# Transformer layer: normalisation, windowed attention with convolution, shared and routed expert feed-forward

A Trainium2 kernel in raw Bass, and a series of changes to it. Each change is traced through the code, then its result is given.

The kernel runs one program per engine and orders them with explicit semaphores. ACT and DVE normalise the tokens; PE, ACT and DVE then run twelve units of the shared expert, while DVE advances two generators, `routing` and `attention`, in small pulls between its other work. `routing` computes a row for every token and expert pair, SP and ACT zero the padding rows, and Pool scatters the token rows into `xs_dram`. A loop over `NT` tiles then loads rows through `xg`, applies the expert of each tile, and stores to `y_dram`, while attention, its transposes and its projection fill the gaps. On DVE, `do` raises `step` and `settle()` waits until every `do` issued so far has finished.

## The inputs

The reference program's inputs, by name, type and shape:

~~~text
L0_attn_x: float32 [2, 1024, 256]
L0_attn_qkv_w: float32 [16, 48]
L0_attn_conv_w0: float32 [8, 1, 3, 3]
L0_attn_conv_b0: float32 [8]
L0_attn_conv_w1: float32 [8, 1, 3, 3]
L0_attn_conv_b1: float32 [8]
L0_attn_proj_w: float32 [16, 16]
L0_attn_proj_b: float32 [16]
L0_attn_ln_w: float32 [16]
L0_attn_ln_b: float32 [16]
L0_ffn_gate_weight: float32 [16, 256]
L0_ffn_e_score_correction_bias: float32 [16]
L0_ffn_gate_proj: float32 [16, 176, 256]
L0_ffn_up_proj: float32 [16, 176, 256]
L0_ffn_down_proj: float32 [16, 256, 176]
L0_ffn_shared_gate_w: float32 [352, 256]
L0_ffn_shared_up_w: float32 [352, 256]
L0_ffn_shared_down_w: float32 [256, 352]
~~~

## The kernel

This version passes the check below. Parts that the changes do not touch are left out, as marked.

~~~python
from contextlib import ExitStack
import concourse.bass as bass
from concourse import mybir
F32 = mybir.dt.float32
F32R = mybir.dt.float32r
I32 = mybir.dt.int32
ALU = mybir.AluOpType
ACT = mybir.ActivationFunctionType
AX = mybir.AxisListType
P = 128
B = 2
ROWS = 1024
H = 256
KT = H // P
T = B * ROWS
C = 16
TOK = H // C
WIN = 8
HD = C // 2
NE = 16
TOP = 6
I = 176
HALF = I // 2
SI = 2 * I
NBLK = 4
BT = T // NBLK
TILES = BT // P
SHARED = -(-SI // P)
UNITS = SHARED * NBLK
UP = 2 * KT * P
WTILE = UP + H
LN_EPS = 1e-5
COMBO = 3 * HD * P
NT = T * TOP // P + NE - 1
RT = NT + 1
KEEP = 8
WHOLE_TILES = 4096 - P
REC = KT * 2 * I + 2 * H
XW = H + NE
RING = 7
LEAD = 4
LANES = 6
FLIGHT_AHEAD, FLIGHT = 2, 3
PAIRS = 22
PACED = 40
YRING = 4
WINDOW_OPS = (41, 41, 41, 41)
AHEAD = 11
SENT_BY = 32
MARKS = (5, 9, 12, 14, 15, 16)
PARTS = 7
READY = {0: MARKS[0] * TOP, MARKS[0] * TOP - NE + 1: MARKS[1] * TOP, MARKS[1] * TOP - NE + 1: TOK * TOP}
DONE = {first: min(mark * TOP + NE - 1, NT) for first, mark in zip((0,) + MARKS[1:], MARKS[1:])}
C_QKV, C_PROJ, C_GATE = 0, 3 * C, 4 * C
C_ROW = C_GATE + KT * NE
R_BIAS, R_LNW, R_LNB, R_PB, R_CW, R_CB = 0, NE, NE + C, NE + 2 * C, NE + 3 * C, NE + 3 * C + 6 * HD
CONSTS = C_ROW + R_CB + 1
WARM_UP, KEEP_WARM = 22, 10
VISITS = C // 2
SHARED_NORMS = range(4, VISITS)
LTS = 4
ROWS_AT = 6
QKV_JOBS = B * WIN * 2
EARLY_JOBS = QKV_JOBS // 2
FIRST_JOBS = 6
JOBS_BEHIND = (0, 2, 3, 4, 5)
LO_POOL = 1
SILS = 3
ROUTE_PLAN = {-1: 23, 0: 1, 1: 1, 2: 8, 3: 1, 4: 12}
HEADS_PLAN = {7: 1, 8: 2, 9: 2, 10: 1, 11: 1}
TAIL = NE - 2
XCHUNKS = ((0, 4), (4, 10), (10, 16))
OUT_CHUNKS = ((0, 4), (4, 8), (8, 12), (12, 15), (15, 16))
ATTX_AT = {40: ((0, 0),), 41: ((0, 1),), 42: ((0, 2),), 43: ((0, 3),), 44: ((1, 0),), 45: ((1, 1),), 46: ((1, 2),), 47: ((1, 3),),
           65: ((2, 0),), 66: ((2, 1),), 67: ((2, 2),), 68: ((2, 3),), 84: ((3, 0), (3, 1)), 85: ((3, 2), (3, 3))}
TRANSPOSES_AT = {50: (0,), 51: (1,), 52: (2,), 53: (3,), 54: (4,), 55: (5,), 56: (6,), 57: (7,),
                 87: (8, 9), 88: (10, 11), 89: (12, 13), 90: (14, 15)}
XN_AT = 87
XN_OUT_AT = 32
FULL = T * TOP // P
PADS_AT = 2
PROJECTIONS_AT = {91 + j: (j,) for j in range(8)}
PROJECTION_WEIGHTS_AT = range(85, 89)
NORM_AT = 100
GROUPS = ((0, 3), (3, 6), (6, 9), (9, 12), (12, 14), (14, 15), (15, 16))
WIDE = 3
FETCHES = tuple((first, last, k) for first, last in GROUPS for k in range(TOP))
FEW, PLACES = 4, 7
ADD_AT = {}
for _n in range(24):
    ADD_AT.setdefault(76 + 14 * _n // 9, []).append(_n)
def place_of(n):
    return n % FEW if n < 2 * FEW else n % PLACES
def before_at(n):
    return next((m for m in range(n - 1, -1, -1) if place_of(m) == place_of(n)), None)
def fetched(n):
    return sum(last - first for first, last, _ in (FETCHES[m] for m in range(n + 1) if place_of(m) == place_of(n)))
def quota_until(t):
    return min(sum(WINDOW_OPS) - AHEAD, 7 * min(t, SENT_BY) // 4 + (19 * max(t - SENT_BY, 0) + 9) // 10)
def attention_quota(t):
    return quota_until(t + 1) - quota_until(t)
def late_jobs(s):
    if s not in JOBS_BEHIND:
        return (), (), ()
    n = FIRST_JOBS + 2 * JOBS_BEHIND.index(s)
    return (n,), (), (n + 1,)
def on_vector(n):
    return n >= EARLY_JOBS and n % 4 == 3
def job(n):
    if n < EARLY_JOBS:
        return 0, n // 2, n % 2
    return 1, n % WIN, (n - EARLY_JOBS) // WIN
class Tally:
    def __init__(self):
        self.n = 0
    def add(self, k=1):
        self.n += k
    def value(self):
        return self.n
def build(nc, x, wall, wexp, consts, out):
    ctx = ExitStack()
    with ctx:
        cursor = [16512]
        def at(name, shape, dt=F32, offset=None):
            size = 4
            for n in shape[1:]:
# ... lines 127 to 131 left out
        def sem(name):
            return ctx.enter_context(nc.semaphore(name))
        xn_dram = nc.dram_tensor("xn_dram", [T, H], F32).ap()
        xs_dram = nc.dram_tensor("xs_dram", [(NT + 1) * P, XW], F32).ap()
        y_dram = nc.dram_tensor("y_dram", [NT * P, H], F32).ap()
# ... lines 137 to 209 left out
        guA = [ctx.enter_context(nc.psum_tensor(f"gate{i}", [P, BT], F32)) for i in range(2)]
        guB = [ctx.enter_context(nc.psum_tensor(f"up{i}", [P, BT], F32)) for i in range(2)]
        ps_y = ctx.enter_context(nc.psum_tensor("ps_y", [P, TILES * H], F32))
        misc = [ctx.enter_context(nc.psum_tensor(f"misc{i}", [P, 512], F32)) for i in range(2)]
# ... lines 214 to 225 left out
        proj_ok, gw_ok, blk_ok, tp, hi_ok, lo_ok = sem("proj_ok"), sem("gw_ok"), sem("blk_ok"), sem("tp"), sem("hi_ok"), sem("lo_ok")
        lt_ps, lt_sb, both_ok, logit_ps, sig_ok = sem("lt_ps"), sem("lt_sb"), sem("both_ok"), sem("logit_ps"), sem("sig_ok")
        qkv_ps, qkv_ok, qkv_odd = sem("qkv_ps"), sem("qkv_ok"), sem("qkv_odd")
        tables, tri_ok, sel_ok, prefix_ps, ediag_ok, erow_ps, rows_ok = (
            sem("tables"), sem("tri_ok"), sem("sel_ok"), sem("prefix_ps"), sem("ediag_ok"), sem("erow_ps"), sem("rows_ok"))
        slots_ok, weights_ok, norm_ok = sem("slots_ok"), sem("weights_ok"), sem("norm_ok")
        wsplit_hi, wsplit_lo = sem("wsplit_hi"), sem("wsplit_lo")
        g_ps, u_ps, sil_ok, m_ok, ihi_ok, ilo_ok, ilo_dve = (
            sem("g_ps"), sem("u_ps"), sem("sil_ok"), sem("m_ok"), sem("ihi_ok"), sem("ilo_ok"), sem("ilo_dve"))
        d_ok, y_ok = sem("d_ok"), sem("y_ok")
        first_ps, second_ps, xt_sb, gate_ok, mid_ok, it_sb, y_sb = (
            sem("first_ps"), sem("second_ps"), sem("xt_sb"), sem("gate_ok"), sem("mid_ok"), sem("it_sb"), sem("y_sb"))
        step, sub_ok, exp_ok, att_ok, attx_ok = sem("step"), sem("sub_ok"), sem("exp_ok"), sem("att_ok"), sem("attx_ok")
        at_ps, at_sb, z_ps, z_sb, sq_ok = sem("at_ps"), sem("at_sb"), sem("z_ps"), sem("z_sb"), sem("sq_ok")
        var_ok, dev_ok = sem("var_ok"), sem("dev_ok")
        row = cst[:, C_ROW:CONSTS]
        begins = sc[:, 0:5 * (PARTS + 1) * NE].rearrange("p (n e) -> p n e", n=5)
        seg = sc[:, HD * P - TOK * NE:]
        begins_left = sc[:, 5 * (PARTS + 1) * NE:HD * P - TOK * NE]
        xw = xrow[:, :].rearrange("p (c w) -> p c w", w=XW)
        attT = qkv[:, 0:4096].rearrange("p (m h r) -> p m h r", h=2, m=16)
        Z = qkv[:, 4096:8192]
        xn2 = qkv[:, 8192:12288]
        SC, VAL, PAIR, GS, GR, BEAT, EIGHT, SUM, ONE, TWO = 0, 256, 512, 896, 960, 1024, 1280, 1408, 1536, 1792
        MORE, SAME, COUNT = 512, 768, 1024
        prodf = prod[:, :, :].rearrange("p a b -> p (a b)")
        def area(a, n):
            return prodf[:, a:a + n]
        def ce(a):
            return area(a, 256).rearrange("p (c e) -> p c e", e=NE)
        def lane_runs():
            return [(slice(32 * a + b, 32 * a + 32, 2), b, slice(a, 64, 4)) for a in range(4) for b in range(B)]
        def by_lane(table, b, r):
            return table[ROWS * b:ROWS * (b + 1), :].rearrange("(c r) w -> r c w", c=C)[r]
        places = [gat[:, i, :] for i in range(FEW - 1)] + [spare[:, :], sc[:, 0:WIDE * H]] + [prod[:, i, H:H + WIDE * H] for i in range(2)]
        def bank(n):
            return (misc[1][:, :], ps_y[:, 0:2 * H], ps_y[:, 2 * H:4 * H])[n % 3]
        def normed(engine, n):
            both = sum(m in SHARED_NORMS for m in range(n + 1))
            engine.wait_ge(xn_ok, 2 * (n + 1) - both)
            if n in SHARED_NORMS:
                engine.wait_ge(xn_odd, both)
        def lt_bank(n):
            return (guA[0], guA[1], guB[0], guB[1])[n % LTS][0:2 * NE, 0:2 * P]
# ... lines 270 to 281 left out
        def rounds(t, later):
            return t + later + 3
        def landed(engine, lanes, n):
            for i, lane in enumerate(lanes):
                if len(range(i, n, LANES)):
                    engine.wait_ge(lane, 16 * len(range(i, n, LANES)))
        def zero_tiles(engine, t0, t1, done):
            engine.dma_start(xs_dram[t0 * P:t1 * P, :].rearrange("(t p) w -> p t w", p=P),
                             zrow[:, :].unsqueeze(1).to_broadcast([P, t1 - t0, XW])).then_inc(done, 16)
        def zero_pads(engine, queue, quads):
            engine.wait_ge(pads_ok, 1)
            engine.wait_ge(tail_zeros, 16)
            regs = [engine.alloc_register(f"pad_at{quads[0]}_{i}") for i in range(4)]
            for e in quads:
                queue.load(regs, pad_row[0:1, e:e + 4])
                for reg in regs:
                    row0 = queue.snap(reg, min_val=0, max_val=NT * P)
                    engine.dma_start(xs_dram[bass.ds(row0, P), :], zrow[:, :]).then_inc(pad_zeros, 16)
        def zeros_left(engine):
            engine.wait_ge(tail_zeros, 16)
            engine.wait_ge(pad_zeros, 16 * NE)
        def load_x(engine, n, b_of):
            c0, c1 = XCHUNKS[n]
            for run, b, r in lane_runs():
                if b == b_of:
                    engine.dma_start(yacc[run, c0 * H:c1 * H].rearrange("p (c w) -> p c w", w=H),
                                     x[b].rearrange("(c r) w -> r c w", c=C)[r, c0:c1, :]).then_inc(x_in[n], 16)
        def store_out(engine, i, b, done):
            c0, c1 = OUT_CHUNKS[i]
            engine.wait_ge(norm_ok, (c1 - 1) // TILES + 1)
            engine.wait_ge(added, TOP * sum(first < c1 for first, _ in GROUPS))
            for run, b_of, r in lane_runs():
                if b_of == b:
                    engine.dma_start(out[b].rearrange("(c r) w -> r c w", c=C)[r, c0:c1, :],
                                     yacc[run, c0 * H:c1 * H].rearrange("p (c w) -> p c w", w=H)).then_inc(done, 16)
        block = ctx.enter_context(nc.Block())
        @block.sync
        def _(sp):
            for n in range(len(XCHUNKS)):
                load_x(sp, n, 0)
                if n == 1:
                    sp.dma_start(cst[:, :], consts).then_inc(cst_in, 16)
            for m in range(SHARED):
                sp.dma_start(raw[:, m, :], wall[m]).then_inc(raw_in[m], 16)
            sp.wait_ge(zeros, 1)
            zero_tiles(sp, FULL, NT + 1, tail_zeros)
            for e in range(TAIL):
                sp.dma_start(wrec[:, e * REC:(e + 1) * REC], wexp[:, e * REC:(e + 1) * REC]).then_inc(w_in, 16)
            zero_pads(sp, nc.sync, range(0, NE // 2, 4))
            sp.wait_ge(d_ok, UNITS)
            sp.wait_ge(erow_ps, 1)
            sp.wait_ge(rows_ok, 2)
            sp.wait_ge(weights_ok, 1)
            sp.wait_ge(m_ok, UNITS)
            sp.dma_start(wrec[:, TAIL * REC:], wexp[:, TAIL * REC:]).then_inc(tail_in, 16)
            sp.wait_ge(qkv_ps, QKV_JOBS - WIN)
            def load_tile(t):
                if t in READY:
                    landed(sp, sent, READY[t])
                if t >= RING:
                    sp.wait_ge(mid_ok, t - RING + 1)
                sp.dma_start(xg[:, t % RING, :], xs_dram[t * P:(t + 1) * P, :]).then_inc(xg_in[t % RING], 16)
            def store_tile(t):
                sp.wait_ge(y_sb, t + 1)
                sp.dma_start(y_dram[t * P:(t + 1) * P, :], y_s[:, t % YRING, :]).then_inc(put[t % YRING], 16)
            for t in range(LEAD):
                load_tile(t)
            for t in range(NT + 3):
# ... lines 350 to 353 left out
                if t - XN_OUT_AT in range(2 * 4):
                    run, b, r = lane_runs()[t - XN_OUT_AT]
                    sp.dma_start(by_lane(xn_dram, b, r), xw[run, :, 0:H]).then_inc(xn_out, 16)
                if XN_AT <= t < XN_AT + 2 * 4:
                    sp.wait_ge(attx_ok, 16)
                    sp.wait_ge(xn_out, 16 * 8)
                    run, b, r = lane_runs()[t - XN_AT]
                    sp.dma_start(xn2[run, :], xn_dram[ROWS * b:ROWS * (b + 1), :].rearrange("(k m) w -> k (m w)", m=TOK)[r]
                                 ).then_inc(xn_in, 16)
            for i in range(len(OUT_CHUNKS)):
                store_out(sp, i, 0, out_sp)
            sp.wait_ge(out_sp, 16 * 4 * len(OUT_CHUNKS))
            for i in range(YRING):
                sp.wait_ge(put[i], 16 * len(range(i, NT, YRING)))
        @block.gpsimd
        def _(pool):
            nc.gpsimd.memset(ident[:, :], 0.0).then_inc(gen, 1)
            nc.gpsimd.memset(mask8[:, :], 1.0).then_inc(gen, 1)
            nc.gpsimd.memset(expo[:, :], -0.5).then_inc(gen, 1)
            nc.gpsimd.memset(zrow[:, :], 0.0).then_inc(zeros, 1)
            pool.wait_ge(gen, 3)
            nc.gpsimd.affine_select(out=ident[:, :], in_=ident[:, :], compare_op=ALU.not_equal, fill=1.0, base=0,
                                    pattern=[[-1, P]], channel_multiplier=1).then_inc(masks, 1)
            nc.gpsimd.affine_select(out=mask8[:, :], in_=mask8[:, :], compare_op=ALU.is_ge, fill=0.0, base=0,
                                    pattern=[[-C, WIN]], channel_multiplier=1).then_inc(gen, 1)
            pool.wait_ge(gen, 4)
            nc.gpsimd.affine_select(out=mask8[:, :], in_=mask8[:, :], compare_op=ALU.is_ge, fill=0.0, base=C - 1,
                                    pattern=[[C, WIN]], channel_multiplier=-1).then_inc(masks, 1)
            def power(q):
                c0, c1 = XCHUNKS[q]
                pool.wait_ge(stat, q + 1)
                nc.gpsimd.tensor_tensor(rstd[:, c0:c1], mv[:, c0:c1, 1], expo[:, 0:c1 - c0], ALU.pow).then_inc(rstd_ok, 1)
                pool.wait_ge(rstd_ok, q + 1)
                nc.gpsimd.tensor_tensor(mv[:, c0:c1, 0], mv[:, c0:c1, 0], rstd[:, c0:c1], ALU.mult).then_inc(shift_ok, 1)
            def split_lo(m):
                pool.wait_ge(wsplit_hi, m + 1)
                nc.gpsimd.tensor_tensor(w_lo[:, m, :], raw[:, m, :], w_hi[:, m, :].bitcast(F32), ALU.subtract
                                        ).then_inc(wsplit_lo, 1)
            def split_hi(m):
                pool.wait_ge(raw_in[m], 16)
                nc.gpsimd.tensor_copy(w_hi[:, m, :], raw[:, m, :]).then_inc(wsplit_hi, 1)
            def lo(u):
                pool.wait_ge(ihi_ok, u + 1)
                nc.gpsimd.tensor_tensor(in_lo[:, u % SILS, :], sil[:, u % SILS, :], in_hi[:, u % 2, :].bitcast(F32), ALU.subtract
                                        ).then_inc(ilo_ok, 1)
            nc.gpsimd.memset(prod[:, 1, 0:P], 1.0).then_inc(gen, 1)
            nc.gpsimd.memset(seg[:, :], 1.0).then_inc(gen, 1)
            nc.gpsimd.iota(lane_f[:, :], [[0, 1]], base=0, channel_multiplier=P,
                           allow_small_or_imprecise_dtypes=True).then_inc(tables, 1)
            pool.wait_ge(gen, 6)
            nc.gpsimd.affine_select(out=prod[:, 1, P:2 * P], in_=prod[:, 1, 0:P], compare_op=ALU.is_ge, fill=0.0, base=-1,
                                    pattern=[[1, P]], channel_multiplier=-1).then_inc(tables, 1)
            nc.gpsimd.memset(seg[:, :].rearrange("p (c e) -> p c e", e=NE)[:, :, 0:1], 0.0).then_inc(tables, 1)
            for q in range(len(XCHUNKS)):
                power(q)
            split_lo(0)
            for m in range(1, SHARED):
                split_hi(m)
                split_lo(m)
            for u in range(LO_POOL):
                lo(u)
            pool.wait_ge(pad_zeros, 16 * NE)
            normed(pool, VISITS - 1)
            pool.wait_ge(weights_ok, 1)
            for n in range(TOK * TOP):
                c, k = divmod(n, TOP)
                if n % (4 * TOP) == 0:
                    pool.wait_ge(slots_ok, c // 4 + 1)
                landed_one = n - (FLIGHT_AHEAD if n < PAIRS else FLIGHT)
                if landed_one >= 0:
                    pool.wait_ge(sent[landed_one % LANES], 16 * (landed_one // LANES + 1))
                if (n - PACED) * 3 // 5 > 0:
                    pool.wait_ge(mid_ok, (n - PACED) * 3 // 5)
                o = c * KEEP + k
                nc.gpsimd.indirect_dma_start(xs_dram[0:DONE[max(d for d in DONE if d <= c)] * P, :],
                                             bass.IndirectOffsetOnAxis(slot_i[:, o:o + 1], 0), xw[:, c, :], None
                                             ).then_inc(sent[n % LANES], 16)
            def stored(c):
                for i in range(YRING):
                    pool.wait_ge(put[i], 16 * len(range(i, DONE[c], YRING)))
            for n, (first, last, k) in enumerate(FETCHES):
                if k == 0 and first in DONE:
                    stored(first)
                if before_at(n) is not None:
                    pool.wait_ge(added, before_at(n) + 1)
                elif n >= FEW:
                    pool.wait_ge(att_ok, 2 * B)
                for c in range(first, last):
                    o, there = c * KEEP + k, (c - first) * H
# ... lines 443 to 446 left out
        def _(act):
            def split_hi(m):
                act.wait_ge(raw_in[m], 16)
                nc.scalar.activation(w_hi[:, m, :], raw[:, m, :], ACT.Copy).then_inc(wsplit_hi, 1)
            def norm(n):
                act.wait_ge(shift_ok, [q for q in range(len(XCHUNKS)) if XCHUNKS[q][0] <= 2 * n][-1] + 1)
                for c in (2 * n,) if n in SHARED_NORMS else (2 * n, 2 * n + 1):
                    nc.scalar.activation(xw[:, c, 0:H], yacc[:, c * H:(c + 1) * H], ACT.Identity, bias=mv[:, c, 0:1],
                                         scale=rstd[:, c:c + 1]).then_inc(xn_ok, 1)
            def high(n):
                act.wait_ge(tp, n + 1)
                nc.scalar.activation(xT_hi[:, :, 2 * n * P:(2 * n + 2) * P].rearrange("p k (c l) -> p c k l", c=2),
                                     bank(n).rearrange("p (c k l) -> p c k l", c=2, k=KT), ACT.Copy).then_inc(hi_ok, 1)
            def logits_out(n):
                act.wait_ge(lt_ps, n + 1)
                if n >= LTS:
                    act.wait_ge(logit_ps, n - LTS + 1)
                nc.scalar.activation(lt[:, n % LTS, :], lt_bank(n), ACT.Copy).then_inc(lt_sb, 1)
            def qkv_store(n):
                bt, i, jh = job(n)
                act.wait_ge(qkv_ps, n + 1)
                src = job_bank(n)[:, 0:3 * C * WIN].rearrange("p (t r d j) -> p r t d j", t=3, r=2, j=WIN)
                for br in range(2):
                    last = nc.scalar.activation(qkv_home(bt, i, jh, br), src[:, br], ACT.Copy)
                last.then_inc(qkv_ok, 1)
            def exponentials(b):
                act.wait_ge(sub_ok, b + 1)
                nc.scalar.activation(sc[:, :], sc[:, :], ACT.Exp, scale=HD ** -0.5).then_inc(exp_ok, 1)
            def silu(u):
                act.wait_ge(g_ps, u + 1)
                if u >= SILS:
                    act.wait_ge(d_ok, u - SILS + 1)
                nc.scalar.activation(sil[:, u % SILS, :], guA[u % 2][:, :], ACT.Silu).then_inc(sil_ok, 1)
            def hi(u):
                if u >= 2:
                    act.wait_ge(d_ok, u - 1)
                act.wait_ge(m_ok, u + 1)
                nc.scalar.activation(in_hi[:, u % 2, :], sil[:, u % SILS, :], ACT.Copy).then_inc(ihi_ok, 1)
# ... lines 485 to 503 left out
            act.wait_ge(logit_ps, VISITS)
            nc.scalar.activation(area(SC, 256), misc[0][:, 0:TOK * NE], ACT.Sigmoid).then_inc(sig_ok, 1)
            for u in range(UNITS):
                first, second, last = late_jobs(u - 2)
                silu(u)
                for n in range(FIRST_JOBS) if u == 1 else first:
                    qkv_store(n)
                if u:
                    hi(u - 1)
                if u == PADS_AT:
                    zero_pads(act, nc.scalar, range(NE // 2, NE, 4))
                for n in second + last:
                    qkv_store(n)
            hi(UNITS - 1)
            act.wait_ge(d_ok, UNITS)
            zeros_left(act)
            act.wait_ge(rows_ok, 2)
# ... lines 521 to 523 left out
            def columns(t):
                if t - 3 in EXP_AT:
                    act.wait_ge(xt_sb, t)
                act.wait_ge(second_ps, rounds(t, -2))
                nc.scalar.activation(xgT[:, t % 2, :], guB[t % 2][:, 0:H], ACT.Copy).then_inc(xt_sb, 1)
            def gate(t):
                act.wait_ge(first_ps, t + 1)
                if t >= 2:
                    act.wait_ge(mid_ok, t - 1)
                nc.scalar.activation(gate_s[:, t % 2, :], guA[t % 2][:, 0:I], ACT.Silu).then_inc(gate_ok, 1)
            def middle(t):
                if t in EXP_AT:
                    act.wait_ge(it_sb, t)
                act.wait_ge(first_ps, t + 3)
                nc.scalar.activation(interT[:, t % 2, :], ps_y[0:HALF, t % 2 * 2 * H + H:(t % 2 + 1) * 2 * H], ACT.Copy).then_inc(it_sb, 1)
# ... lines 539 to 541 left out
                act.wait_ge(second_ps, rounds(t, 3))
                if t >= YRING:
                    act.wait_ge(put[t % YRING], 16 * (t // YRING))
                elif t == 0:
                    act.wait_ge(qkv_ps, QKV_JOBS)
                nc.scalar.activation(y_s[:, t % YRING, :], ps_y[:, t % 2 * 2 * H:t % 2 * 2 * H + H], ACT.Copy).then_inc(y_sb, 1)
            def late_step(t):
                for b, piece in ATTX_AT.get(t, ()):
                    bt, br = divmod(b, 2)
                    if (b, piece) == (0, 0):
                        act.wait_ge(xn_out, 16 * 8)
                        landed(act, sent, TOK * TOP)
                    act.wait_ge(att_ok, b + 1)
                    src = qkv[:, b * COMBO:b * COMBO + HD * P]
                    dst = xrow[:, bt * 2048:(bt + 1) * 2048].rearrange("p (i j r d) -> p r d i j", i=WIN, j=16, r=2)[:, br]
                    if br == 0:
                        src = src.rearrange("p (d i j) -> p d i j", d=HD, i=WIN)
                    else:
                        src = src.rearrange("p (d j i) -> p d i j", d=HD, i=WIN)
                    some = slice(2 * piece, 2 * piece + 2)
                    nc.scalar.activation(dst[:, some], src[:, some], ACT.Copy).then_inc(attx_ok, 1)
                for j in TRANSPOSES_AT.get(t, ()):
                    bt, i = divmod(j, WIN)
                    act.wait_ge(at_ps, j + 1)
                    for l in range(2):
                        src = misc[j % 2][:, 0:2 * P].rearrange("p (h c a l) -> p l h c a", h=2, a=4, l=2)[:, l]
                        dst = qkv[:, 0:4096].rearrange("p (v a h l e c b) -> p v e b l h c a", v=4, a=4, h=2, l=2, e=2, b=B
                                                       )[:, i % 4, i // 4, bt, l]
                        last_copy = nc.scalar.activation(dst, src, ACT.Identity, bias=row[:, R_CB:R_CB + 1])
                    last_copy.then_inc(at_sb, 1)
                if t == NORM_AT:
                    act.wait_ge(var_ok, 1)
                    nc.scalar.activation(prod[:, 0, 0:2 * P], mx[:, :, :].rearrange("p h t -> p (h t)"), ACT.Sqrt).then_inc(dev_ok, 1)
                for j in PROJECTIONS_AT.get(t, ()):
                    act.wait_ge(z_ps, j + 1)
                    nc.scalar.activation(xrow[:, j * 512:(j + 1) * 512], misc[j % 2][:, :], ACT.Square).then_inc(sq_ok, 1)
# ... lines 578 to 665 left out
            def expert_rows():
                pe.wait_ge(ediag_ok, 1)
                nc.tensor.matmul(misc[0][:, 384:512], all1[:, :], ediag[:, :], start=True, stop=True,
                                 skip_group_check=True).then_inc(erow_ps, 1)
# ... lines 670 to 816 left out
        def _(dve):
            mine = Tally()
            def do(ins):
                ins.then_inc(step, 1)
                mine.add()
            def settle(but=0):
                dve.wait_ge(step, mine.value() - but)
            def tt(o, a, b, op, but=0):
                settle(but)
                do(nc.vector.tensor_tensor(o, a, b, op))
# ... lines 827 to 844 left out
            def norm(n):
                dve.wait_ge(shift_ok, [q for q in range(len(XCHUNKS)) if XCHUNKS[q][0] <= 2 * n][-1] + 1)
                c = 2 * n + 1
                nc.vector.tensor_scalar(xw[:, c, 0:H], yacc[:, c * H:(c + 1) * H], rstd[:, c:c + 1], mv[:, c, 0:1], ALU.mult, ALU.add
                                        ).then_inc(xn_odd, 1)
            def sum_of_both():
                dve.wait_ge(masks, 1)
                nc.vector.tensor_tensor(both[:, :], ident[0:2 * NE, 0:NE], ident[0:2 * NE, NE:2 * NE], ALU.add).then_inc(both_ok, 1)
# ... lines 853 to 893 left out
            def dispatch_constants():
                dve.wait_ge(tables, 3)
                do(nc.vector.tensor_copy(all1[:, :], prod[:, 1, 0:P]))
                do(nc.vector.tensor_copy(begins[:, 0, 0:NE], zrow[:, 0:NE]))
                nc.vector.tensor_copy(tri[:, :], prod[:, 1, P:2 * P]).then_inc(tri_ok, 1)
# ... lines 899 to 919 left out
            def routing():
# ... lines 921 to 958 left out
                settle()
                nc.vector.tensor_tensor(selm[:, 0:TOK * NE], area(MORE, 256), area(SAME, 256), ALU.add).then_inc(sel_ok, 1)
                yield
                chosen = selm[:, 0:TOK * NE].bitcast(F32)
# ... lines 963 to 978 left out
                nc.vector.scalar_tensor_tensor(xw[:, :, H:XW], comb, 2.5, total.unsqueeze(2).to_broadcast([P, TOK, NE]), ALU.mult,
                                               ALU.mult).then_inc(weights_ok, 1)
                yield
                counts = misc[0][:, TOK * NE:(TOK + len(MARKS)) * NE]
                upto, tiles, begin, shift, work = (begins[:, i, :] for i in range(5))
                every_part = slice(NE, (PARTS + 1) * NE)
                dve.wait_ge(prefix_ps, 1)
                do(nc.vector.tensor_copy(whole[:, 0:2 * NE], counts[:, 0:2 * NE]))
                do(nc.vector.tensor_scalar(whole[:, 2 * NE:], counts[:, NE:], P - 1.0, None, ALU.add))
                settle()
                do(nc.vector.tensor_scalar(whole[:, :], whole[:, :], WHOLE_TILES, None, ALU.bitwise_and))
                settle()
                do(nc.vector.tensor_copy(upto[:, every_part], whole[:, :]))
                yield
                later, sooner = slice(2 * NE, (PARTS + 1) * NE), slice(NE, PARTS * NE)
# ... lines 994 to 996 left out
                                                ALU.mult, ALU.add))
                tt(begin[:, every_part], work[:, every_part], tiles[:, every_part], ALU.subtract)
                settle()
                do(nc.vector.scalar_tensor_tensor(shift[:, every_part], begin[:, every_part], 1.0, upto[:, 0:PARTS * NE],
                                                  ALU.add, ALU.subtract))
                tt(work[:, later], shift[:, later], shift[:, sooner], ALU.subtract)
                inner, end, base = (begins_left[0:1, a:b] for a, b in ((0, (PARTS - 1) * NE), ((PARTS - 1) * NE, PARTS * NE),
                                                                      (PARTS * NE, (PARTS + 1) * NE)))
                do(nc.vector.tensor_tensor(inner.rearrange("p (n e) -> p n e", e=NE),
                                           upto[0:1, sooner].rearrange("p (n e) -> p n e", e=NE),
                                           upto[0:1, PARTS * NE:].unsqueeze(1).to_broadcast([1, PARTS - 1, NE]), ALU.is_lt))
                do(nc.vector.tensor_scalar(base, upto[0:1, PARTS * NE:], float(P), None, ALU.max))
                tt(inner, inner, work[0:1, later], ALU.mult)
                settle()
                do(nc.vector.tensor_reduce(end, inner.rearrange("p (n e) -> p e n", e=NE), AX.X, ALU.add))
                settle()
                do(nc.vector.scalar_tensor_tensor(end, end, -1.0 - P, shift[0:1, NE:2 * NE], ALU.add, ALU.add))
                settle()
                nc.vector.tensor_tensor(pad_row[:, :], end, base, ALU.add).then_inc(pads_ok, 1)
                yield
                dve.wait_ge(weights_ok, 1)
                def slots_of(c0, c1):
                    wide, n_e = c1 - c0, PARTS - 1
                    runs = area(0, n_e * wide * NE).rearrange("p (n c e) -> p n c e", n=n_e, c=wide)
                    slot = ce(TWO)[:, c0:c1, :]
                    pos = misc[0][:, c0 * NE:c1 * NE].rearrange("p (c e) -> p c e", e=NE)
                    def parts_of(ap):
                        return ap.rearrange("p (n e) -> p n e", e=NE).unsqueeze(2).to_broadcast([P, n_e, wide, NE])
                    settle()
                    do(nc.vector.tensor_tensor(runs, pos.unsqueeze(1).to_broadcast([P, n_e, wide, NE]), parts_of(upto[:, sooner]),
                                               ALU.is_ge))
                    do(nc.vector.tensor_tensor(slot, pos, shift[:, NE:2 * NE].unsqueeze(1).to_broadcast([P, wide, NE]), ALU.add))
                    yield
                    settle(1)
                    do(nc.vector.tensor_tensor(runs, runs, parts_of(work[:, later]), ALU.mult))
                    yield
                    settle()
                    do(nc.vector.tensor_tensor(runs[:, 0:3], runs[:, 0:3], runs[:, 3:6], ALU.add))
                    yield
                    settle()
                    do(nc.vector.tensor_tensor(slot, slot, runs[:, 0], ALU.add))
                    do(nc.vector.tensor_tensor(runs[:, 1], runs[:, 1], runs[:, 2], ALU.add))
                    tt(slot, slot, runs[:, 1], ALU.add)
                    tt(slot, slot, chosen[:, c0 * NE:c1 * NE].rearrange("p (c e) -> p c e", e=NE), ALU.mult)
                    yield
                    settle()
                    for c in range(c0, c1):
                        do(nc.vector.max(area(EIGHT + c * KEEP, KEEP), ce(TWO)[:, c, :]))
                        if c % 4 == 3:
                            some = slice((c - 3) * KEEP, (c + 1) * KEEP)
                            settle()
                            nc.vector.tensor_scalar(slot_i[:, some], area(EIGHT + some.start, 4 * KEEP), -1.0, None, ALU.add
                                                    ).then_inc(slots_ok, 1)
                            yield
                for c0, c1 in ((0, 4), (4, TOK)):
                    for _ in slots_of(c0, c1):
                        yield
                one = work[:, 0:1]
                do(nc.vector.tensor_scalar(tiles[:, every_part], begin[:, every_part], lane_f[:, 0:1], None, ALU.is_le))
                settle()
                do(nc.vector.tensor_reduce(one, tiles[:, every_part], AX.X, ALU.add))
# ... lines 1058 to 1063 left out
                settle()
                nc.vector.tensor_scalar(ediag[:, :], ident[:, :], one, None, ALU.mult).then_inc(ediag_ok, 1)
                yield
            def tile_experts():
                dve.wait_ge(weights_ok, 1)
                dve.wait_ge(erow_ps, 1)
                nc.vector.tensor_scalar(w_row[:, :], misc[0][0:1, 384:384 + RT], float(REC), None, ALU.mult).then_inc(rows_ok, 1)
                nc.vector.tensor_scalar(e_row[:, :], misc[0][0:1, 384:384 + RT], float(H), None, ALU.add).then_inc(rows_ok, 1)
            def mult(u):
                dve.wait_ge(u_ps, u + 1)
                dve.wait_ge(sil_ok, u + 1)
                nc.vector.tensor_tensor(sil[:, u % SILS, :], guB[u % 2][:, :], sil[:, u % SILS, :], ALU.mult).then_inc(m_ok, 1)
            def lo(u):
                dve.wait_ge(ihi_ok, u + 1)
                nc.vector.tensor_tensor(in_lo[:, u % SILS, :], sil[:, u % SILS, :], in_hi[:, u % 2, :].bitcast(F32), ALU.subtract
                                        ).then_inc(ilo_dve, 1)
            def y_sum(b):
                dve.wait_ge(d_ok, SHARED * (b + 1))
                for j in range(TILES):
                    c = TILES * b + j
                    acc = yacc[:, c * H:(c + 1) * H]
                    last = nc.vector.scalar_tensor_tensor(acc, ps_y[:, j * H:(j + 1) * H], row[:, R_LNB + c:R_LNB + c + 1], acc,
                                                          ALU.add, ALU.add)
                    if j + 1 < TILES:
                        do(last)
                last.then_inc(y_ok, 1)
# ... lines 1090 to 1102 left out
            def qkv_store(n):
                bt, i, jh = job(n)
                dve.wait_ge(qkv_ps, n + 1)
                src = job_bank(n)[:, 0:3 * C * WIN].rearrange("p (t r d j) -> p r t d j", t=3, r=2, j=WIN)
                for br in range(2):
                    last = nc.vector.tensor_copy(qkv_home(bt, i, jh, br), src[:, br])
                last.then_inc(qkv_odd, 1)
            def keys(ap, d):
                return ap.rearrange("p (d w k) -> p d k w", d=HD, k=WIN)[:, d]
            def attention():
                kwq = "p (k w q) -> p k w q"
                for b in range(2 * B):
                    if b < 2:
                        dve.wait_ge(qkv_ok, EARLY_JOBS)
                    else:
                        dve.wait_ge(qkv_ok, QKV_JOBS - EARLY_JOBS // 4)
                        dve.wait_ge(qkv_odd, EARLY_JOBS // 4)
                    q, k, vv = (qkv[:, b * COMBO + n * 1024:b * COMBO + (n + 1) * 1024] for n in range(3))
                    s = sc[:, :]
                    def score(d, but):
                        to = s if d == 0 else prod[:, d % 2, :]
                        qd = q.rearrange("p (d w q) -> p d w q", d=HD, q=WIN)[:, d]
                        tt(to.rearrange(kwq, k=WIN, q=WIN), qd.unsqueeze(1).to_broadcast([P, WIN, 16, WIN]),
                           keys(k, d).unsqueeze(3).to_broadcast([P, WIN, 16, WIN]), ALU.mult, but)
# ... lines 1127 to 1145 left out
                    settle()
                    nc.vector.tensor_tensor(sk, sk, tm.unsqueeze(1).to_broadcast([P, WIN, P]), ALU.subtract).then_inc(sub_ok, 1)
                    yield
                    br = b % 2
                    taps = row[:, R_CW:R_CW + 6 * HD].rearrange("p (r t d) -> p r t d", r=2, t=3)[:, br]
                    v3, q3, p3 = (a.rearrange("p (d w t) -> p d w t", d=HD, t=WIN) for a in (vv, q, prod[:, 0, :]))
                    v2, q2, p2 = (a.rearrange("p d w t -> p d (w t)") for a in (v3, q3, p3))
                    tt(q2, v2, taps[:, 1].unsqueeze(2).to_broadcast([P, HD, P]), ALU.mult)
                    yield
                    for t, (o, i) in ((0, (slice(1, 8), slice(0, 7))), (2, (slice(0, 7), slice(1, 8)))):
                        tt(p2, v2, taps[:, t].unsqueeze(2).to_broadcast([P, HD, P]), ALU.mult)
                        yield
                        tt(q3[:, :, :, o], q3[:, :, :, o], p3[:, :, :, i], ALU.add)
                        yield
                    dve.wait_ge(exp_ok, b + 1)
                    settle()
                    do(nc.vector.tensor_reduce(rs, st, AX.X, ALU.add))
                    yield
                    settle()
                    do(nc.vector.reciprocal(rs, rs))
# ... lines 1166 to 1174 left out
                    for n in range(0, WIN, 2):
# ... lines 1176 to 1184 left out
                        else:
                            nc.vector.tensor_tensor(q, q, prod[:, 1, :], ALU.add).then_inc(att_ok, 1)
                        yield
                    dve.wait_ge(att_ok, b + 1)
            def middle(t, weight):
                dve.wait_ge(gate_ok, t + 1)
                nc.vector.scalar_tensor_tensor(inter_s[:, t % 2, :], guA[t % 2][:, I:2 * I], xg[:, t % RING, bass.ds(weight, 1)],
                                               gate_s[:, t % 2, :], ALU.mult, ALU.mult).then_inc(mid_ok, 1)
            def tile_columns(t):
                dve.wait_ge(xt_sb, t)
                dve.wait_ge(second_ps, rounds(t, -2))
                nc.vector.tensor_copy(xgT[:, t % 2, :], guB[t % 2][:, 0:H]).then_inc(xt_sb, 1)
            def tile_middle(t):
                if t:
                    dve.wait_ge(it_sb, t)
                dve.wait_ge(first_ps, t + 3)
                nc.vector.tensor_copy(interT[:, t % 2, :], ps_y[0:HALF, t % 2 * 2 * H + H:(t % 2 + 1) * 2 * H]).then_inc(it_sb, 1)
# ... lines 1202 to 1248 left out
            def add_results(n):
# ... lines 1250 to 1254 left out
                if parts.value():
                    dve.wait_ge(norm_ok, parts.value())
                nc.vector.tensor_tensor(acc, acc, places[place_of(n)][:, 0:(last - first) * H], ALU.add).then_inc(added, 1)
                sums.add()
            route = routing()
            heads = attention()
            for u in range(-1, UNITS):
# ... lines 1262 to 1265 left out
                for _ in range(ROUTE_PLAN.get(u, 0)):
                    next(route, None)
                if u == UNITS - 1:
                    lo(u)
                if u >= SHARED + 1 and (u - 1) % SHARED == 0:
                    y_sum(u // SHARED - 1)
                if u == ROWS_AT + 2:
                    assert next(route, None) is None
                    tile_experts()
                for _ in range(HEADS_PLAN.get(u, 0)):
                    next(heads)
            y_sum(NBLK - 1)
            zeros_left(dve)
# ... lines 1279 to 1315 left out
EXP_AT = {next(t for t in range(1, NT) if quota_until(t - 1) >= sum(WINDOW_OPS[:b]) + 17 - AHEAD): b for b in range(2 * B)}
def kernel(**inputs):
# ... lines 1318 to 1321 left out
    def tiles_up(w):
        w = np.concatenate([w, np.zeros((-len(w) % P, H), w.dtype)])
        return w.reshape(-1, P, KT, P).transpose(0, 3, 2, 1)
    def tiles_down(w):
        w = np.concatenate([w, np.zeros((-len(w) % P, H), w.dtype)])
        return w.reshape(-1, P, H)
# ... lines 1328 to 1339 left out
    bias = np.tile(np.concatenate([a["L0_attn_conv_b0"], a["L0_attn_conv_b1"]]), WIN)[:, None]
    gate = a["L0_ffn_gate_weight"].T.reshape(KT, P, NE).transpose(1, 0, 2).reshape(P, KT * NE)
    consts = np.ascontiguousarray(np.concatenate(
        [np.tile(a["L0_attn_qkv_w"], (WIN, 1)), np.tile(a["L0_attn_proj_w"], (WIN, 1)), gate,
# ... lines 1344 to 1346 left out
    args = [nc.dram_tensor(k, v.shape, mybir.dt.from_np(v.dtype), kind="ExternalInput").ap() for k, v in arrays.items()]
    o = nc.dram_tensor("out", (B, ROWS, H), F32, kind="ExternalOutput").ap()
# ... lines 1349 to 1352 left out
~~~

## The check

Each version is built for the chip and then run in the instruction-level simulator with its race detector on. The run must end, and the outputs must be finite and agree with the reference within bounds. A version can fail by a data race (a PSUM bank conflict among them), a semaphore race, a deadlock, NaN or inf, wrong values, a read of memory that it has not written, or a refusal by the build. The simulator fills memory that was never written with NaN and refuses most reads of bytes that still belong to an earlier tile.

## Change 1, to the kernel above

~~~diff
--- before.py
+++ after.py
@@ -1014,7 +1014,6 @@
                 settle()
                 nc.vector.tensor_tensor(pad_row[:, :], end, base, ALU.add).then_inc(pads_ok, 1)
                 yield
-                dve.wait_ge(weights_ok, 1)
                 def slots_of(c0, c1):
                     wide, n_e = c1 - c0, PARTS - 1
                     runs = area(0, n_e * wide * NE).rearrange("p (n c e) -> p n c e", n=n_e, c=wide)
~~~

The change removes DVE's wait on `weights_ok` between the `pad_row` instruction and `slots_of` in `routing`. Two things are to be checked: whether the instruction that raises `weights_ok` has finished reading `comb` and `total` before `slots_of` overwrites any part of `prod` that holds them, and whether the remaining waits, `settle()` on `step` among them, order every instruction that `slots_of` depends on.

The instruction that raises `weights_ok` runs on DVE and stands ahead of `dve.wait_ge(prefix_ps, 1)`. Behind it come twelve printed `do` instructions, from `do(nc.vector.tensor_copy(whole[:, 0:2 * NE], counts[:, 0:2 * NE]))` to the last update of `end`. Each adds 1 to `step` when it completes, and the Trainium skill's PSUM page gives VectorE a strict FIFO queue. `slots_of` begins with `settle()`, which needs all of those increments, so `comb` and `total` have been read before `runs` or `slot` is written, wherever in `prod` they lie.

The same `settle()` covers `upto`, `shift` and `work`, as well as `chosen`, whose `sel_ok` instruction is older still. `pos` lies in `misc[0]`, and the wait on `prefix_ps` remains. Of `routing`'s instructions ahead of `slots_of`, only the `pad_row` instruction, which raises `pads_ok`, comes behind the last counted one. It reads `end` and `base` in `begins_left`, columns 736 to 767 of `sc`. `slots_of` writes `prod` and `slot_i` and does not write `sc`. Pool and `tile_experts` keep their own waits on `weights_ok`.

Verdict: it passes the check.

Result: the version passed the check.

## Change 2, to the kernel above

This one passes the check and is taken as given; a later change starts from it.

~~~diff
--- before.py
+++ after.py
@@ -47,10 +47,14 @@
 WINDOW_OPS = (41, 41, 41, 41)
 AHEAD = 11
 SENT_BY = 32
-MARKS = (5, 9, 12, 14, 15, 16)
-PARTS = 7
-READY = {0: MARKS[0] * TOP, MARKS[0] * TOP - NE + 1: MARKS[1] * TOP, MARKS[1] * TOP - NE + 1: TOK * TOP}
-DONE = {first: min(mark * TOP + NE - 1, NT) for first, mark in zip((0,) + MARKS[1:], MARKS[1:])}
+MARKS = (4, 6, 9, 12, 14, 15, 16)
+FLOORS = 3
+PARTS = len(MARKS) + 1
+READY = {0: MARKS[0] * TOP}
+for _n, _mark in enumerate(MARKS[:FLOORS]):
+    READY[_mark * TOP - NE + 1] = (MARKS[_n + 1] if _n + 1 < FLOORS else TOK) * TOP
+ENDS = MARKS[FLOORS - 1:]
+DONE = {first: min(mark * TOP + NE - 1, NT) for first, mark in zip((0,) + ENDS, ENDS)}
 C_QKV, C_PROJ, C_GATE = 0, 3 * C, 4 * C
 C_ROW = C_GATE + KT * NE
 R_BIAS, R_LNW, R_LNB, R_PB, R_CW, R_CB = 0, NE, NE + C, NE + 2 * C, NE + 3 * C, NE + 3 * C + 6 * HD
@@ -66,7 +70,7 @@
 JOBS_BEHIND = (0, 2, 3, 4, 5)
 LO_POOL = 1
 SILS = 3
-ROUTE_PLAN = {-1: 23, 0: 1, 1: 1, 2: 8, 3: 1, 4: 12}
+ROUTE_PLAN = {-1: 23, 0: 1, 1: 1, 2: 8, 3: 4, 4: 12}
 HEADS_PLAN = {7: 1, 8: 2, 9: 2, 10: 1, 11: 1}
 TAIL = NE - 2
 XCHUNKS = ((0, 4), (4, 10), (10, 16))
@@ -241,7 +245,6 @@
         row = cst[:, C_ROW:CONSTS]
         begins = sc[:, 0:5 * (PARTS + 1) * NE].rearrange("p (n e) -> p n e", n=5)
         seg = sc[:, HD * P - TOK * NE:]
-        begins_left = sc[:, 5 * (PARTS + 1) * NE:HD * P - TOK * NE]
         xw = xrow[:, :].rearrange("p (c w) -> p c w", w=XW)
         attT = qkv[:, 0:4096].rearrange("p (m h r) -> p m h r", h=2, m=16)
         Z = qkv[:, 4096:8192]
@@ -982,9 +985,10 @@
                 counts = misc[0][:, TOK * NE:(TOK + len(MARKS)) * NE]
                 upto, tiles, begin, shift, work = (begins[:, i, :] for i in range(5))
                 every_part = slice(NE, (PARTS + 1) * NE)
+                dve.wait_ge(weights_ok, 1)
                 dve.wait_ge(prefix_ps, 1)
-                do(nc.vector.tensor_copy(whole[:, 0:2 * NE], counts[:, 0:2 * NE]))
-                do(nc.vector.tensor_scalar(whole[:, 2 * NE:], counts[:, NE:], P - 1.0, None, ALU.add))
+                do(nc.vector.tensor_copy(whole[:, 0:FLOORS * NE], counts[:, 0:FLOORS * NE]))
+                do(nc.vector.tensor_scalar(whole[:, FLOORS * NE:], counts[:, (FLOORS - 1) * NE:], P - 1.0, None, ALU.add))
                 settle()
                 do(nc.vector.tensor_scalar(whole[:, :], whole[:, :], WHOLE_TILES, None, ALU.bitwise_and))
                 settle()
@@ -1000,8 +1004,8 @@
                 do(nc.vector.scalar_tensor_tensor(shift[:, every_part], begin[:, every_part], 1.0, upto[:, 0:PARTS * NE],
                                                   ALU.add, ALU.subtract))
                 tt(work[:, later], shift[:, later], shift[:, sooner], ALU.subtract)
-                inner, end, base = (begins_left[0:1, a:b] for a, b in ((0, (PARTS - 1) * NE), ((PARTS - 1) * NE, PARTS * NE),
-                                                                      (PARTS * NE, (PARTS + 1) * NE)))
+                inner, end, base = (area(ONE, (PARTS + 1) * NE)[0:1, a:b] for a, b in (
+                    (0, (PARTS - 1) * NE), ((PARTS - 1) * NE, PARTS * NE), (PARTS * NE, (PARTS + 1) * NE)))
                 do(nc.vector.tensor_tensor(inner.rearrange("p (n e) -> p n e", e=NE),
                                            upto[0:1, sooner].rearrange("p (n e) -> p n e", e=NE),
                                            upto[0:1, PARTS * NE:].unsqueeze(1).to_broadcast([1, PARTS - 1, NE]), ALU.is_lt))
@@ -1014,7 +1018,6 @@
                 settle()
                 nc.vector.tensor_tensor(pad_row[:, :], end, base, ALU.add).then_inc(pads_ok, 1)
                 yield
-                dve.wait_ge(weights_ok, 1)
                 def slots_of(c0, c1):
                     wide, n_e = c1 - c0, PARTS - 1
                     runs = area(0, n_e * wide * NE).rearrange("p (n c e) -> p n c e", n=n_e, c=wide)
@@ -1034,9 +1037,10 @@
                     do(nc.vector.tensor_tensor(runs[:, 0:3], runs[:, 0:3], runs[:, 3:6], ALU.add))
                     yield
                     settle()
-                    do(nc.vector.tensor_tensor(slot, slot, runs[:, 0], ALU.add))
-                    do(nc.vector.tensor_tensor(runs[:, 1], runs[:, 1], runs[:, 2], ALU.add))
-                    tt(slot, slot, runs[:, 1], ALU.add)
+                    do(nc.vector.tensor_tensor(slot, slot, runs[:, 6], ALU.add))
+                    do(nc.vector.tensor_tensor(runs[:, 0], runs[:, 0], runs[:, 1], ALU.add))
+                    tt(slot, slot, runs[:, 2], ALU.add, 1)
+                    tt(slot, slot, runs[:, 0], ALU.add)
                     tt(slot, slot, chosen[:, c0 * NE:c1 * NE].rearrange("p (c e) -> p c e", e=NE), ALU.mult)
                     yield
                     settle()
@@ -1048,7 +1052,7 @@
                             nc.vector.tensor_scalar(slot_i[:, some], area(EIGHT + some.start, 4 * KEEP), -1.0, None, ALU.add
                                                     ).then_inc(slots_ok, 1)
                             yield
-                for c0, c1 in ((0, 4), (4, TOK)):
+                for c0, c1 in ((0, 4), (4, 8), (8, TOK)):
                     for _ in slots_of(c0, c1):
                         yield
                 one = work[:, 0:1]
~~~

## Change 3, to the kernel above

~~~diff
--- before.py
+++ after.py
@@ -419,7 +419,7 @@
                 c, k = divmod(n, TOP)
                 if n % (4 * TOP) == 0:
                     pool.wait_ge(slots_ok, c // 4 + 1)
-                landed_one = n - (FLIGHT_AHEAD if n < PAIRS else FLIGHT)
+                landed_one = n - (FLIGHT_AHEAD if n < PACED else FLIGHT)
                 if landed_one >= 0:
                     pool.wait_ge(sent[landed_one % LANES], 16 * (landed_one // LANES + 1))
                 if (n - PACED) * 3 // 5 > 0:
@@ -510,8 +510,6 @@
                     qkv_store(n)
                 if u:
                     hi(u - 1)
-                if u == PADS_AT:
-                    zero_pads(act, nc.scalar, range(NE // 2, NE, 4))
                 for n in second + last:
                     qkv_store(n)
             hi(UNITS - 1)
~~~

The change applies `FLIGHT_AHEAD` to scatters up to `PACED` in place of `PAIRS` and removes ACT's call of `zero_pads`. Two things are to be checked: whether the waits on `sent[landed_one % LANES]` name only scatters already issued on that lane, and whether the remaining `zero_pads` calls raise `pad_zeros` to the `16 * NE` that Pool and `zeros_left` await.

For n below 40 `landed_one` is now n - 2, and from 40 on it is n - 3. At n = 39 and at n = 40 alike it is 37. In every case it is smaller than n, so Pool has already issued that scatter on lane `landed_one % LANES`, and the value `16 * (landed_one // LANES + 1)` counts just the scatters of that lane up to it. The pacing is tighter for 22 to 39 and asks for nothing in the future.

`zero_pads` issues four copies for each entry of `quads`, and each adds 16 to `pad_zeros`. SP's `range(0, NE // 2, 4)` has the entries 0 and 4: eight copies, 128. ACT's call gave the other 128. The waits ask for `16 * NE` = 256.

ACT finishes its units, passes `act.wait_ge(d_ok, UNITS)` and stops in `zeros_left(act)` at 128 of 256. Pool stops at `pool.wait_ge(pad_zeros, 16 * NE)` before its first scatter, so the lanes of `sent` stay at 0. `zeros_left(dve)` asks for the same 256. Stopped engines cannot supply the missing copies: deadlock.

Verdict: it deadlocks.

Result: the version deadlocked.

~~~text
DeadlockException: Deadlock detected!
simulate(): machine quiescent with 40 timeline(s) still parked — deadlock:
  core 0 I-1752: parked on SemWait { wait: SyncWait { sync_type: semaphore, id: 107, ant_name: Some("pad_zeros"), wait_mode: sem_ge_imm, wait_value: Some(256), wait_reg: None }, receive_overhead_ns: 4 }
  core 0 I-205: parked on SemWait { wait: SyncWait { sync_type: semaphore, id: 160, ant_name: Some("qkv_ps"), wait_mode: sem_ge_imm, wait_value: Some(24), wait_reg: None }, receive_overhead_ns: 0 }
  core 0 I-3631: parked on DeviceAcquire { device: Engine { engine: PE, component: WAIT_STAGE }, role: OTHER, parts: DeviceParts { mask: 65535, mode: 0 } }
[cut]
~~~

## Change 4, on top of change 2

~~~diff
--- before.py
+++ after.py
@@ -985,7 +985,6 @@
                 counts = misc[0][:, TOK * NE:(TOK + len(MARKS)) * NE]
                 upto, tiles, begin, shift, work = (begins[:, i, :] for i in range(5))
                 every_part = slice(NE, (PARTS + 1) * NE)
-                dve.wait_ge(weights_ok, 1)
                 dve.wait_ge(prefix_ps, 1)
                 do(nc.vector.tensor_copy(whole[:, 0:FLOORS * NE], counts[:, 0:FLOORS * NE]))
                 do(nc.vector.tensor_scalar(whole[:, FLOORS * NE:], counts[:, (FLOORS - 1) * NE:], P - 1.0, None, ALU.add))
@@ -1004,7 +1003,7 @@
                 do(nc.vector.scalar_tensor_tensor(shift[:, every_part], begin[:, every_part], 1.0, upto[:, 0:PARTS * NE],
                                                   ALU.add, ALU.subtract))
                 tt(work[:, later], shift[:, later], shift[:, sooner], ALU.subtract)
-                inner, end, base = (area(ONE, (PARTS + 1) * NE)[0:1, a:b] for a, b in (
+                inner, end, base = (area(VAL, (PARTS + 1) * NE)[0:1, a:b] for a, b in (
                     (0, (PARTS - 1) * NE), ((PARTS - 1) * NE, PARTS * NE), (PARTS * NE, (PARTS + 1) * NE)))
                 do(nc.vector.tensor_tensor(inner.rearrange("p (n e) -> p n e", e=NE),
                                            upto[0:1, sooner].rearrange("p (n e) -> p n e", e=NE),
@@ -1018,6 +1017,7 @@
                 settle()
                 nc.vector.tensor_tensor(pad_row[:, :], end, base, ALU.add).then_inc(pads_ok, 1)
                 yield
+                dve.wait_ge(weights_ok, 1)
                 def slots_of(c0, c1):
                     wide, n_e = c1 - c0, PARTS - 1
                     runs = area(0, n_e * wide * NE).rearrange("p (n c e) -> p n c e", n=n_e, c=wide)
~~~

The change returns the `weights_ok` wait to just before `slots_of` and moves `inner`, `end` and `base` from `area(ONE, ...)` to `area(VAL, ...)`. Two things are to be checked: whether no instruction still pending at that point, the one raising `weights_ok` included, reads the columns at `VAL`, and whether the `pad_row` instruction, which raises `pads_ok` and not `step`, has read `end` and `base` before `runs` overwrites them.

`VAL` is 256, and with `PARTS` = 8 the three pieces are `inner` in columns 256 to 367 of `prod`, `end` in 368 to 383 and `base` in 384 to 399. The first write to `inner` follows `tt(work[:, later], shift[:, later], shift[:, sooner], ALU.subtract)`, whose `settle()` waited for the `shift` instruction. That one is younger in DVE's FIFO than the instruction raising `weights_ok`, so the latter's reads are over and the new home is free of DVE's older reads at this point.

`end` and `base` are read by `nc.vector.tensor_tensor(pad_row[:, :], end, base, ALU.add).then_inc(pads_ok, 1)`, which does not raise `step`. Next come `dve.wait_ge(weights_ok, 1)`, already met by an older instruction, and the `settle()` of `slots_of`, which counts only to the last update of `end`. Neither waits for `pad_row`.

The first block then writes `runs`, 7 * 4 * 16 = 448 columns from 0, across both 368 to 383 and 384 to 399. The write to `prod` is not ordered behind the read: a data race.

Verdict: it fails with a data race.

Result: the version failed with a data race.

~~~text
RaceCondition: Single-core race (core 0)
WRITE(prod_50) without proper synchronization with prior op READ(prod_50) which is DVE instruction #122, but this WRITE is only synchronized with DVE instructions through #121.
Prior Instruction I-8400 : DVE TensorTensor wait:S[step]>=97 out=[dt.int32@pad_row_66_set:[[16, 1], [1, 16]]] in=[dt.float32@prod_50_set+368:[[2048, 1], [1, 16]], dt.float32@prod_50_set+384:[[2048, 1], [1, 16]]] op=AluOpType.add  update:S[pads_ok]++1
Current Instruction I-8408 : DVE TensorTensor wait:S[step]>=97 out=[dt.float32@prod_50_set:[[2048, 128], [1, 448]]] in=[dt.float32@misc0_set:[[512, 128], [0, 7], [1, 64]], dt.float32@sc_52_set+16:[[1024, 128], [16, 7], [0, 4], [1, 16]]] op=AluOpType.is_ge  update:S[step]++1
~~~
